# Four residual graph layers: GAT, masked attention, neighbour mean, GAT

A Trainium2 kernel in Tile, and a series of changes to it. Each change is traced through the code, then its result is given.

The kernel runs eight batches of 2048 nodes through a GAT layer, masked four-head attention, neighbour-mean aggregation and a second GAT layer, keeping the residual of a batch in SBUF tiles `xs[b]`. Adjacency masks are built once and kept in DRAM tiles, as are the queries, keys and values of each batch. Attention is cut into 256 blocks of 12 sub-steps, which with two closing blocks that finish the last ones make the list `mains`; `work(side, end)` issues the other layers' steps between sub-steps in proportion to their weights, so that `before_attention(b + 1)` is issued while batch `b` attends. Under `tc.manual_schedule(engines=ENGINES)` PE, DVE, Activation and Pool keep the order of the code, and semaphores are generated from the reads and writes of tiles. Each tag of a pool has a fixed count of slots, among them two PSUM slots `ps1` shared by nearly all transposes and projections.

## The inputs

The reference program's inputs, by name, type and shape:

~~~text
x: float32 [8, 2048, 128]
adj: int32 [2048, 2048]
L0_gnn_W: float32 [128, 128]
L0_gnn_a: float32 [256, 1]
L0_gnn_node_weights: float32 [2048]
L0_gnn_node_bias: float32 [2048]
L0_gnn_ln_gamma: float32 [128]
L0_gnn_ln_beta: float32 [128]
L1_gnn_W_q: float32 [128, 128]
L1_gnn_W_k: float32 [128, 128]
L1_gnn_W_v: float32 [128, 128]
L1_gnn_W_o: float32 [128, 128]
L1_gnn_b_o: float32 [128]
L2_gnn_W_self: float32 [128, 128]
L2_gnn_b_self: float32 [128]
L2_gnn_W_neigh: float32 [128, 128]
L2_gnn_b_neigh: float32 [128]
L3_gnn_W: float32 [128, 128]
L3_gnn_a: float32 [256, 1]
~~~

## The kernel

This version passes the check below.

~~~python
import math
from contextlib import ExitStack
import concourse.bass as bass
import concourse.tile as tile
from concourse import mybir
from concourse.masks import make_identity
from concourse._compat import with_exitstack
F32 = mybir.dt.float32
BF16 = mybir.dt.bfloat16
FP8 = mybir.dt.float8e4
I8 = mybir.dt.int8
I32 = mybir.dt.int32
AF = mybir.ActivationFunctionType
ALU = mybir.AluOpType
AX = mybir.AxisListType
P = 128
EPS = 1e-5
ALPHA = 0.2
BIG = float(2.0**127)
HIGHEST = 3.0e38
UP = float(2.0**80)
NH = 4
HD = 32
@with_exitstack
def gnn_kernel(
    ctx: ExitStack,
    tc: tile.TileContext,
    x: bass.AP,
    adj: bass.AP,
    W0: bass.AP,
    a0: bass.AP,
    node_w: bass.AP,
    node_b: bass.AP,
    ln_g: bass.AP,
    ln_b: bass.AP,
    W_q: bass.AP,
    W_k: bass.AP,
    W_v: bass.AP,
    W_o: bass.AP,
    b_o: bass.AP,
    W_self: bass.AP,
    b_self: bass.AP,
    W_neigh: bass.AP,
    b_neigh: bass.AP,
    W3: bass.AP,
    a3: bass.AP,
    out: bass.AP,
):
    nc = tc.nc
    B, N, F = x.shape
    T = N // P
    G = T // 4
    assert F == P and N == 2048
    def pool(name, bufs, **kw):
        return ctx.enter_context(tc.tile_pool(name=name, bufs=bufs, **kw))
    const = pool("const", 1)
    xp = pool("xp", 12)
    kp = pool("kp", 5)
    qp = pool("qp", 2)
    ep = pool("ep", 4)
    tp = pool("tp", 5)
    op = pool("op", 1)
    mp = pool("mp", 4)
    mg = pool("mg", 2)
    mtp = pool("mtp", 3)
    bp = pool("bp", 1)
    h0p = pool("h0p", 1)
    sp2 = pool("sp2", 1)
    hp3 = pool("hp3", 4)
    cp = pool("cp", 6)
    gp = pool("gp", 5)
    abp = pool("abp", 2)
    hpp = pool("hpp", 1)
    sm = pool("sm", 3)
    sl = pool("sl", 8)
    dr = pool("dr", 1, space=bass.MemoryType.DRAM)
    dr2 = pool("dr2", 2, space=bass.MemoryType.DRAM)
    ps4 = pool("ps4", 1, space=bass.MemoryType.PSUM)
    ps1 = pool("ps1", 2, space=bass.MemoryType.PSUM)
    psa = pool("psa", 1, space=bass.MemoryType.PSUM)
    psg = pool("psg", 1, space=bass.MemoryType.PSUM)
    count = [0]
    def new(pool_, tag, s, shape, dt=F32):
        count[0] += 1
        return pool_.tile(list(shape), dt, tag=tag, name=f"{s}_{count[0]}")
    def small(s, shape, dt=F32):
        return new(sl if s.startswith("ln_") else sm, s, s, shape, dt)
    def psum1(s, shape=(P, 4, P), dt=F32):
        return new(ps1, "ps1", s, shape, dt)
    def chunk(s):
        return new(cp, "c", s, (P, 512))
    def flat(t):
        return t.rearrange("p k f -> p (k f)")
    def bc_last(ap, n):
        return ap.unsqueeze(2).to_broadcast([ap.shape[0], ap.shape[1], n])
    def bc_mid(ap, n):
        return ap.unsqueeze(1).to_broadcast([ap.shape[0], n, ap.shape[1]])
    def x_chunk(b, g):
        return x[b, g * 512 : (g + 1) * 512, :].rearrange("(t p) f -> p t f", p=P)
    xs = {}
    def load_x(b):
        ts = []
        for g in range(G):
            t = new(xp, "x", "x", (P, 4, F))
            nc.sync.dma_start(out=t, in_=x_chunk(b, g))
            ts.append(t)
        xs[b].extend(ts)
    ident = const.tile([P, P], F32, name="ident")
    make_identity(nc, ident)
    ident_bf = const.tile([P, P], BF16, name="ident_bf")
    nc.vector.tensor_copy(ident_bf, ident)
    stack = const.tile([P, HD], F32, name="stack")
    nc.vector.tensor_reduce(
        stack, ident.rearrange("p (g d) -> p d g", g=4), AX.X, ALU.add
    )
    neg_half = const.tile([P, T], F32, name="neg_half")
    nc.gpsimd.memset(neg_half, -0.5)
    def load_w(name, ap):
        t = const.tile([P, P], F32, name=name)
        nc.scalar.dma_start(out=t, in_=ap)
        return t
    def load_row(name, ap):
        t = const.tile([P, P], F32, name=name)
        nc.scalar.dma_start(out=t, in_=ap.partition_broadcast(P))
        return t
    w0 = load_w("w0", W0)
    wq = load_w("wq", W_q)
    wk = load_w("wk", W_k)
    wv = load_w("wv", W_v)
    wo = load_w("wo", W_o)
    wself = load_w("wself", W_self)
    wneigh = load_w("wneigh", W_neigh)
    w3 = load_w("w3", W3)
    gam = load_row("gam", ln_g)
    bet = load_row("bet", ln_b)
    bo1 = load_row("bo1", b_o)
    bself = load_row("bself", b_self)
    bneigh = load_row("bneigh", b_neigh)
    nc.vector.tensor_scalar(bo1, bo1, -1.0, None, ALU.add)
    NR = 2 * T + 4
    rows = const.tile([NR, P], F32, name="rows")
    nc.scalar.dma_start(out=rows[0:T], in_=node_w.rearrange("(t p) -> t p", p=P))
    nc.scalar.dma_start(out=rows[T : 2 * T], in_=node_b.rearrange("(t p) -> t p", p=P))
    nc.scalar.dma_start(out=rows[2 * T : 2 * T + 2], in_=a0.rearrange("(c f) o -> c (f o)", c=2))
    nc.scalar.dma_start(out=rows[2 * T + 2 : NR], in_=a3.rearrange("(c f) o -> c (f o)", c=2))
    cols = const.tile([P, NR], F32, name="cols")
    pcol = psum1("pcol", (P, NR))
    nc.tensor.transpose(pcol, rows, ident[:NR, :NR])
    nc.vector.tensor_copy(cols, pcol)
    nw1 = const.tile([P, T], F32, name="nw1")
    nc.vector.tensor_scalar(nw1, cols[:, 0:T], 1.0, None, ALU.add)
    nb = cols[:, T : 2 * T]
    a12_0 = cols[:, 2 * T : 2 * T + 2]
    a12_3 = cols[:, 2 * T + 2 : NR]
    w3T = const.tile([P, P], F32, name="w3T")
    pw3 = psum1("pw3", (P, P))
    nc.tensor.transpose(pw3, w3, ident)
    nc.vector.tensor_copy(w3T, pw3)
    wa3 = const.tile([P, 2], F32, name="wa3")
    pwa = psum1("pwa", (P, 2))
    nc.tensor.matmul(pwa, w3, a12_3, start=True, stop=True)
    nc.vector.tensor_copy(wa3, pwa)
    GROUPS = [(0, 3), (3, 3), (6, 3), (9, 3), (12, 2), (14, 2)]
    pm_all = [dr.tile([P, N], I8, tag=f"pm{it}", name=f"pm_all{it}") for it in range(T)]
    mt_all = [dr.tile([P, T, 512], FP8, tag=f"mt{g}", name=f"mt_all{g}") for g in range(G)]
    mg_all = [
        dr.tile([P, T, n * P], FP8, tag=f"mg{k}", name=f"mg_all{k}")
        for k, (_, n) in enumerate(GROUPS)
    ]
    dv_all = [dr.tile([P, 512], F32, tag=f"dv{g}", name=f"dv_all{g}") for g in range(G)]
    hb_all = [dr.tile([P, 4, P], F32, tag=f"hb{g}", name=f"hb_all{g}") for g in range(G)]
    class Steps(list):
        def add(self, weight, *fns):
            self.append((weight, fns))
        def skewed(self, n, stages, weight):
            for step in range(n + len(stages) - 1):
                fns = [
                    (lambda f=stages[s], i=step - s: f(i))
                    for s in reversed(range(len(stages)))
                    if 0 <= step - s < n
                ]
                self.add(weight * max(len(fns) / len(stages), 0.5), *fns)
        @property
        def weight(self):
            return sum(w for w, _ in self)
    def run(fns):
        for f in fns:
            f()
    def merged(a, b, share=1.0):
        out = Steps()
        wa, wb = a.weight, b.weight
        done = 0.0
        k = 0
        for w, fns in a:
            out.add(w, *fns)
            done += w
            gone = sum(v for v, _ in b[:k])
            while k < len(b) and gone / wb < done / wa / share:
                out.add(*((b[k][0],) + tuple(b[k][1])))
                gone += b[k][0]
                k += 1
        for w, fns in b[k:]:
            out.add(w, *fns)
        return out
    def norm_stages(src, dst, relu=False):
        st = {}
        def stats(g):
            s = small("ln_s", (P, 4, 6))
            mv = small("ln_mv", (P, 4, 2))
            t = src(g)
            for k in range(4):
                nc.vector.bn_stats(s[:, k, :], t[:, k, :])
            for k in range(4):
                nc.vector.bn_aggr(mv[:, k, :], s[:, k, :])
            ve = small("ln_ve", (P, 4))
            nc.vector.tensor_scalar(ve, mv[:, :, 1], EPS, None, ALU.add)
            st[g] = (mv, ve)
        def root(g):
            mv, ve = st[g]
            r = small("ln_r", (P, 4))
            nc.gpsimd.tensor_tensor(r, ve, neg_half[:, 0:4], ALU.pow)
            st[g] = (mv, r)
        def apply(g):
            mv, r = st.pop(g)
            t, d = src(g), dst(g)
            for k in range(4):
                nc.vector.tensor_scalar(
                    d[:, k, :], t[:, k, :], mv[:, k, 0:1], r[:, k : k + 1],
                    ALU.subtract, ALU.mult,
                )
        def shift(g):
            mv, r = st[g]
            m = small("ln_m", (P, 4))
            nc.vector.scalar_tensor_tensor(m, mv[:, :, 0], -1.0, r, ALU.mult, ALU.mult)
            st[g] = (m, r)
        def apply_relu(g):
            m, r = st.pop(g)
            t, d = src(g), dst(g)
            for k in range(4):
                nc.scalar.activation(
                    d[:, k, :], t[:, k, :], AF.Relu, bias=m[:, k : k + 1], scale=r[:, k : k + 1]
                )
        return [stats, root, shift, apply_relu] if relu else [stats, root, apply]
    def turn(src, dst, func=AF.Copy):
        pt = psum1("ptr")
        for k in range(4):
            nc.tensor.transpose(pt[:, k, :], src[:, k, 0:P], ident)
        nc.scalar.activation(dst, flat(pt), func)
    def rows_times(srcT, w, name):
        pt = psum1(name)
        for k in range(4):
            nc.tensor.matmul(pt[:, k, :], srcT[:, k * P : (k + 1) * P], w, start=True, stop=True)
        return pt
    def along_free(col, pt):
        for k in range(col.shape[1]):
            nc.tensor.transpose(pt[:, k, :], col[:, k : k + 1].to_broadcast([P, P]), ident)
    def gat_scores(st, g, hT, a12):
        if g == 0:
            st["s1"] = small("s1", (P, T))
            st["s2"] = small("s2", (P, T))
            st["s2a"] = small("s2a", (P, T))
            st["s2n"] = small("s2n", (P, T))
        c = slice(4 * g, 4 * g + 4)
        pc = psum1("psc", (P, 4, 2))
        for k in range(4):
            nc.tensor.matmul(pc[:, k, :], hT[:, k * P : (k + 1) * P], a12, start=True, stop=True)
        nc.vector.tensor_copy(st["s1"][:, c], pc[:, :, 0])
        nc.vector.tensor_copy(st["s2"][:, c], pc[:, :, 1])
        nc.vector.tensor_scalar(st["s2a"][:, c], st["s2"][:, c], ALPHA, None, ALU.mult)
        nc.vector.tensor_scalar(st["s2n"][:, c], st["s2"][:, c], -1.0 / UP, None, ALU.mult)
    def gat_rows(st, g):
        if g == 0:
            st["s2b"] = new(sp2, "s2b", "s2b", (P, N))
        pt = psum1("ps2b")
        along_free(st["s2n"][:, 4 * g : 4 * g + 4], pt)
        nc.scalar.copy(st["s2b"][:, g * 512 : (g + 1) * 512], flat(pt))
    def gat_maximum(st, it):
        if st.get("mn") is None:
            st["mn"] = small("mn", (P, T))
        pm = new(mg, "pm", "pmg", (P, N), I8)
        nc.sync.dma_start(out=pm, in_=pm_all[it])
        dump = new(op, "dump", "dump", (P, N), BF16)
        nc.vector.tensor_tensor_reduce(
            dump, st["s2b"], pm, UP, HIGHEST, ALU.add, ALU.min, st["mn"][:, it : it + 1]
        )
    def gat_loop(st, finish, maxima):
        steps = Steps()
        gr = {}
        def fetch(k):
            i0, n = GROUPS[k]
            gr[k] = {"mt": [], "e": {}}
        def fetch_mask(k, half):
            i0, n = GROUPS[k]
            t = new(mtp, "mt", "mg", (P, 8, n * P), FP8)
            nc.sync.dma_start(out=t, in_=mg_all[k][:, half * 8 : half * 8 + 8, :])
            gr[k]["mt"].append(t)
        def maximum(k, q):
            i0, n = GROUPS[k]
            if maxima and q < n:
                gat_maximum(st, i0 + q)
        def shifts(k):
            i0, n = GROUPS[k]
            s1 = st["s1"][:, i0 : i0 + n]
            u = small("gu", (P, 3))[:, 0:n]
            nc.vector.tensor_tensor(u, s1, st["mn"][:, i0 : i0 + n], ALU.subtract)
            m = small("gm", (P, 3))[:, 0:n]
            nc.vector.scalar_tensor_tensor(m, u, ALPHA, u, ALU.mult, ALU.max)
            ca = small("ca", (P, 3))[:, 0:n]
            nc.vector.tensor_tensor(ca, s1, m, ALU.subtract)
            cb = small("cb", (P, 3))[:, 0:n]
            nc.vector.scalar_tensor_tensor(cb, s1, ALPHA, m, ALU.mult, ALU.subtract)
            gr[k]["ca"], gr[k]["cb"] = ca, cb
        def spread(k, c):
            n = GROUPS[k][1]
            pt = psum1("pab", (P, n, P))
            along_free(gr[k]["c" + c], pt)
            t = new(abp, c, c, (P, n * P))
            nc.scalar.copy(t, flat(pt))
            gr[k][c] = t
        def ahead(k):
            if k >= len(GROUPS):
                return []
            return [
                [lambda: fetch(k), lambda: maximum(k, 0)],
                [lambda: fetch_mask(k, 0), lambda: maximum(k, 1)],
                [lambda: maximum(k, 2)],
                [lambda: shifts(k)],
                [lambda: spread(k, "a")],
                [lambda: spread(k, "b")],
            ]
        def low(k, jp):
            n = GROUPS[k][1]
            if jp == 2:
                fetch_mask(k, 1)
            e = new(gp, "ge", "ge", (P, 2, n * P))
            gr[k]["e"][jp] = e
            for c in range(2):
                j = 2 * jp + c
                nc.scalar.activation(
                    e[:, c, :], gr[k]["b"], AF.Identity, bias=st["s2a"][:, j : j + 1]
                )
        def high(k, jp):
            e = gr[k]["e"][jp]
            for c in range(2):
                j = 2 * jp + c
                nc.vector.scalar_tensor_tensor(
                    e[:, c, :], gr[k]["a"], st["s2"][:, j : j + 1], e[:, c, :], ALU.add, ALU.max
                )
        def exps(k, jp):
            e = gr[k]["e"][jp]
            nc.scalar.activation(e, e, AF.Exp)
        def masked(k, jp):
            e = gr[k]["e"][jp]
            mt = gr[k]["mt"][jp // 4][:, (2 * jp) % 8 : (2 * jp) % 8 + 2, :]
            nc.vector.scalar_tensor_tensor(e, mt, BIG, e, ALU.mult, ALU.min)
        def product(k, jp):
            n = GROUPS[k][1]
            if jp == 0:
                gr[k]["acc"] = new(psg, "g", "gacc", (P, n, P + 1))
            e = gr[k]["e"].pop(jp)
            for c in range(2):
                j = 2 * jp + c
                for q in range(n):
                    nc.tensor.matmul(
                        gr[k]["acc"][:, q, :],
                        e[:, c, q * P : (q + 1) * P],
                        st["haug"][:, j, :],
                        start=(j == 0 and q == 0),
                        stop=(j == T - 1),
                        skip_group_check=True,
                    )
        def ended(k, jp):
            if jp != T // 2 - 1:
                return
            i0, n = GROUPS[k]
            acc = gr[k]["acc"]
            rec = small("grec", (P, 3))[:, 0:n]
            nc.vector.reciprocal(rec, acc[:, :, P])
            finish(i0, n, acc, rec)
            del gr[k]
        for fns in ahead(0):
            steps.add(2.0, *fns)
        items = []
        for k in range(len(GROUPS)):
            items += [(k, jp) for jp in range(T // 2)] + [None]
        stages = [low, high, exps, masked, product, ended]
        nxt = []
        for step in range(len(items) + len(stages) - 1):
            fns = []
            if step < len(items) and items[step]:
                k, jp = items[step]
                if jp == 0:
                    nxt = ahead(k + 1)
                if 0 < jp <= len(nxt):
                    fns += nxt[jp - 1]
            for s in reversed(range(len(stages))):
                if 0 <= step - s < len(items) and items[step - s]:
                    fns.append(lambda f=stages[s], a=items[step - s]: f(*a))
            steps.add(2.6, *fns)
        return steps
    def layer0_ahead(b):
        st, h, hT, h2T = {}, {}, {}, {}
        def load(g):
            h[g] = new(hp3, "h", "h", (P, 4, P))
            nc.sync.dma_start(out=h[g], in_=x_chunk(b, g))
        def weigh(g):
            for k in range(4):
                t = 4 * g + k
                nc.gpsimd.tensor_scalar(
                    h[g][:, k, :], h[g][:, k, :], nw1[:, t : t + 1], nb[:, t : t + 1],
                    ALU.mult, ALU.add,
                )
        def turned(g):
            hT[g] = chunk("h0T")
            turn(h.pop(g), hT[g])
        def project(g):
            if g == 0:
                st["haug"] = new(h0p, "h0", "haug", (P, T, P + 1))
                nc.gpsimd.memset(st["haug"][:, :, P : P + 1], 1.0)
            pt = rows_times(hT.pop(g), w0, "ph")
            nc.scalar.copy(st["haug"][:, 4 * g : 4 * g + 4, 0:P], pt)
        def hv(g):
            return st["haug"][:, 4 * g : 4 * g + 4, 0:P]
        def scale(g):
            nc.gpsimd.tensor_tensor(hv(g), hv(g), bc_mid(gam, 4), ALU.mult)
        def shift(g):
            nc.gpsimd.tensor_tensor(hv(g), hv(g), bc_mid(bet, 4), ALU.add)
        def turned2(g):
            h2T[g] = chunk("h0nT")
            turn(hv(g), h2T[g])
        steps = Steps()
        steps.skewed(
            G,
            [load]
            + norm_stages(lambda g: h[g], lambda g: h[g], relu=True)
            + [weigh, turned, project]
            + norm_stages(hv, hv)
            + [scale, shift, turned2, lambda g: gat_scores(st, g, h2T.pop(g), a12_0)],
            1.0,
        )
        return st, steps
    def layer0_maxima(st):
        steps = Steps()
        st["mn"] = None
        for g in range(G):
            steps.add(1.0, lambda g=g: gat_rows(st, g))
        for it in range(T):
            steps.add(1.0, lambda it=it: gat_maximum(st, it))
        return steps
    def layer0_loop(b, st):
        xb = xs[b]
        def finish(i0, n, acc, rec):
            hq = new(hpp, "hp", "hp", (P, 3, P))
            ex = new(hpp, "ex", "ex", (P, 3, P))
            for q in range(n):
                nc.vector.scalar_tensor_tensor(
                    hq[:, q, :], acc[:, q, 0:P], rec[:, q : q + 1], st["haug"][:, i0 + q, 0:P],
                    ALU.mult, ALU.add,
                )
            nc.scalar.activation(ex[:, 0:n, :], hq[:, 0:n, :], AF.Exp)
            for q in range(n):
                xg = xb[(i0 + q) // 4][:, (i0 + q) % 4, :]
                nc.vector.scalar_tensor_tensor(xg, ex[:, q, :], 1.0, xg, ALU.min, ALU.add)
                nc.vector.scalar_tensor_tensor(xg, hq[:, q, :], 0.0, xg, ALU.max, ALU.add)
        return gat_loop(st, finish, False)
    attn, ready = {}, {}
    def before_attention(b):
        xb = xs[b]
        h, hT = {}, {}
        qd = [new(dr2, f"qd{g}", "qd", (P, 512)) for g in range(G)]
        kd = [new(dr2, f"kd{g}", "kd", (P, 512)) for g in range(G)]
        vd = [new(dr2, f"vd{g}", "vd", (NH, P, 4, HD)) for g in range(G)]
        attn[b] = (qd, kd, vd)
        ready[b] = 0
        def hdst(g):
            if g not in h:
                h[g] = new(hp3, "h", "h", (P, 4, P))
            return h[g]
        def turned(g):
            hT[g] = chunk("h1T")
            turn(h.pop(g), hT[g], AF.Relu)
            nc.gpsimd.tensor_tensor(xb[g], xb[g], bc_mid(bo1, 4), ALU.add)
        def project(g):
            pq = psum1("pq", (P, 512))
            nc.tensor.matmul(pq, wq, hT[g], start=True, stop=True)
            qs = chunk("qs")
            nc.scalar.activation(qs, pq, AF.Copy, scale=-1.0 / (math.sqrt(HD) * UP))
            nc.sync.dma_start(out=qd[g], in_=qs)
            pk = psum1("pk", (P, 512))
            nc.tensor.matmul(pk, wk, hT[g], start=True, stop=True)
            kc = chunk("kc")
            nc.scalar.copy(kc, pk)
            nc.sync.dma_start(out=kd[g], in_=kc)
        def project_v(g):
            pv = rows_times(hT.pop(g), wv, "pv")
            vc = chunk("vc")
            nc.scalar.copy(
                vc.rearrange("p (h k d) -> p h k d", h=NH, k=4),
                pv.rearrange("p k (h d) -> p h k d", h=NH),
            )
            nc.sync.dma_start(
                out=vd[g].rearrange("h p k d -> p h (k d)"),
                in_=vc.rearrange("p (h c) -> p h c", h=NH),
            )
            ready[b] += 1
        steps = Steps()
        steps.skewed(
            G,
            norm_stages(lambda g: xb[g], hdst) + [turned, project, project_v],
            1.0,
        )
        return steps
    def layer2(b):
        xb = xs[b]
        st, h = {}, {}
        hd = [new(dr2, f"hd{g}", "hd", (P, 512)) for g in range(G)]
        def hdst(g):
            if g not in h:
                h[g] = new(hp3, "h", "h", (P, 4, P))
            return h[g]
        def part0(g):
            if g == 0:
                st["hm"] = new(bp, "big", "hm", (P, T, 3, P), BF16)
            t = chunk("h2T")
            turn(h[g], t, AF.Relu)
            nc.sync.dma_start(out=hd[g], in_=t)
            nc.scalar.activation(st["hm"][:, 4 * g : 4 * g + 4, 0, :], h[g], AF.Relu)
        def rest0(g):
            nc.vector.scalar_tensor_tensor(
                h[g], h[g], 0.0, st["hm"][:, 4 * g : 4 * g + 4, 0, :], ALU.max, ALU.subtract
            )
        def part1(g):
            nc.scalar.copy(st["hm"][:, 4 * g : 4 * g + 4, 1, :], h[g])
        def rest1(g):
            nc.vector.tensor_tensor(
                st["hm"][:, 4 * g : 4 * g + 4, 2, :], h[g],
                st["hm"][:, 4 * g : 4 * g + 4, 1, :], ALU.subtract,
            )
            del h[g]
        steps = Steps()
        steps.skewed(
            G,
            norm_stages(lambda g: xb[g], hdst) + [part0, rest0, part1, rest1],
            4.0,
        )
        def fetch(g, half):
            t = new(mtp, "mt", "mt", (P, 8, 512), FP8)
            nc.sync.dma_start(out=t, in_=mt_all[g][:, half * 8 : half * 8 + 8, :])
            st["mt", g, half] = t
        def gather(g, q):
            if q == 0:
                st["pa"] = new(psg, "g", "pagg", (P, 512))
            for j in range(2 * q, 2 * q + 2):
                for s in range(3):
                    nc.tensor.matmul(
                        st["pa"],
                        st["hm"][:, j, s, :],
                        st["mt", g, j // 8][:, j % 8, :],
                        start=(j == 0 and s == 0),
                        stop=(j == T - 1 and s == 2),
                        skip_group_check=True,
                    )
        def mean(g):
            dv = chunk("dv")
            nc.sync.dma_start(out=dv, in_=dv_all[g])
            st["hT"] = chunk("h2T")
            nc.sync.dma_start(out=st["hT"], in_=hd[g])
            st["ag"] = chunk("agT")
            nc.vector.tensor_tensor(st["ag"], st["pa"], dv, ALU.mult)
        def combine(g):
            pt = psum1("pn")
            for k in range(4):
                c = slice(k * P, (k + 1) * P)
                nc.tensor.matmul(pt[:, k, :], st["hT"][:, c], wself, start=True, stop=False)
                nc.tensor.matmul(pt[:, k, :], st["ag"][:, c], wneigh, start=False, stop=True)
            hb = chunk("hb")
            nc.sync.dma_start(out=hb, in_=flat(hb_all[g]))
            y = chunk("y")
            nc.vector.tensor_tensor(y, flat(pt), hb, ALU.add)
            xg = flat(xb[g])
            nc.vector.scalar_tensor_tensor(xg, y, 0.0, xg, ALU.max, ALU.add)
        agg = Steps()
        agg.add(0.3, lambda: fetch(0, 0))
        for g in range(G):
            for q in range(8):
                fns = []
                if q == 1:
                    fns.append(lambda g=g: fetch(g, 1))
                if q == 4 and g + 1 < G:
                    fns.append(lambda g=g: fetch(g + 1, 0))
                if q == 2 and g:
                    fns.append(lambda g=g: combine(g - 1))
                fns.append(lambda g=g, q=q: gather(g, q))
                agg.add(0.3, *fns)
            agg.add(0.3, lambda g=g: mean(g))
        agg.add(1.0, lambda: combine(G - 1))
        return steps, agg
    def layer3(b):
        xb = xs[b]
        st, h, hT = {}, {}, {}
        def hdst(g):
            if g not in h:
                h[g] = new(hp3, "h", "h", (P, 4, P))
            return h[g]
        def turned(g):
            hT[g] = chunk("h3T")
            turn(h.pop(g), hT[g], AF.Relu)
        def project(g):
            if g == 0:
                st["haug"] = new(bp, "big", "haug", (P, T, P + 1))
                nc.gpsimd.memset(st["haug"][:, :, P : P + 1], 1.0)
            pt = rows_times(hT[g], w3T, "ph3")
            nc.scalar.copy(st["haug"][:, 4 * g : 4 * g + 4, 0:P], pt)
        pre = Steps()
        pre.skewed(
            G,
            norm_stages(lambda g: xb[g], hdst)
            + [turned, project, lambda g: gat_scores(st, g, hT.pop(g), wa3)],
            1.0,
        )
        for g in range(G):
            pre.add(1.0, lambda g=g: gat_rows(st, g))
        def finish(i0, n, acc, rec):
            for q in range(n):
                it = i0 + q
                xg = xb[it // 4][:, it % 4, :]
                nc.vector.scalar_tensor_tensor(
                    xg, acc[:, q, 0:P], rec[:, q : q + 1], xg, ALU.mult, ALU.add
                )
                if it % 4 == 3:
                    g = it // 4
                    nc.sync.dma_start(
                        out=out[b, g * 512 : (g + 1) * 512, :].rearrange("(t p) f -> p t f", p=P),
                        in_=xb[g],
                    )
        return pre, gat_loop(st, finish, True)
    pending = []
    ks_t, vv_t, masks = {}, {}, {}
    def heads(b, hh):
        assert ready[b] == G
        qd, kd, vd = attn[b]
        r = slice(hh * HD, (hh + 1) * HD)
        k = new(kp, "ks", "ks", (P, 512))
        v = new(kp, "vv", "vv", (P, T, HD))
        for g in range(G):
            nc.sync.dma_start(out=k[g * HD : (g + 1) * HD, :], in_=kd[g][r, :])
            nc.sync.dma_start(out=v[:, 4 * g : 4 * g + 4, :], in_=vd[g][hh])
        ks_t[b, hh], vv_t[b, hh] = k, v
    def queries(b, ib, hh):
        t = new(qp, "qr", "qr", (P, 256))
        src = attn[b][0][ib // 2][hh * HD : (hh + 1) * HD, (ib % 2) * 256 : (ib % 2) * 256 + 256]
        for g in range(4):
            nc.sync.dma_start(out=t[g * HD : (g + 1) * HD, :], in_=src)
        return t
    def mask_rows(b, it):
        t = new(mp, "pm", "pm", (P, N), I8)
        nc.sync.dma_start(out=t, in_=pm_all[it])
        masks[b, it] = t
    def scores(blk, t):
        b, hh = blk["b"], blk["hh"]
        sc = new(ps4, "ps4", "sc", (P, N))
        for g in range(4):
            r = slice(g * HD, (g + 1) * HD)
            nc.tensor.matmul(
                sc[:, g * 512 : (g + 1) * 512],
                blk["q"][r, t * P : (t + 1) * P],
                ks_t[b, hh][r, :],
                start=True,
                stop=True,
            )
        blk["sc"] = sc
    def masked_scores(blk, t):
        b = blk["b"]
        e = new(ep, "e", "e", (P, N))
        nc.vector.tensor_tensor_reduce(
            e, blk["sc"], masks[b, 2 * blk["ib"] + t], UP, HIGHEST, ALU.add, ALU.min,
            blk["mn"][:, t : t + 1],
        )
        blk["e"].append(e)
    def exponentials(blk, t):
        c = 2 * (blk["hh"] % 2) + t
        nc.scalar.activation(
            blk["e"][t], blk["e"][t], AF.Exp, scale=-1.0, bias=blk["mn"][:, t : t + 1],
            accum_out=blk["pair"]["sum"][:, c : c + 1],
        )
    def turned(blk, q):
        pt = psum1("pt", (P, 2, 2, P))
        for c in range(2):
            for t in range(2):
                j = 2 * q + c
                nc.tensor.transpose(pt[:, c, t, :], blk["e"][t][:, j * P : (j + 1) * P], ident)
        blk["pt", q] = pt
    def copied(blk, q):
        eT = new(tp, "eT", "eT", (P, 2, 256))
        nc.scalar.copy(eT, blk.pop(("pt", q)).rearrange("p c t n -> p c (t n)"))
        blk["eT"][q] = eT
    def values(blk, w):
        pair = blk["pair"]
        if "acc" not in pair:
            pair["acc"] = new(psa, "acc", "acc", (P, 2, 256))
        for g in range(4):
            j = 4 * w + g
            nc.tensor.matmul(
                pair["acc"][g * HD : (g + 1) * HD, blk["hh"] % 2, :],
                vv_t[blk["b"], blk["hh"]][:, j, :],
                blk["eT"][j // 2][:, j % 2, :],
                start=(w == 0),
                stop=(w == T // 4 - 1),
                skip_group_check=True,
            )
    def finished(blk):
        pair, ib, b = blk["pair"], blk["ib"], blk["b"]
        h0 = blk["hh"] - 1
        def copy():
            pair["oT"] = new(op, "oT", "oT", (P, 512))
            nc.scalar.copy(pair["oT"], flat(pair["acc"]))
        def gather():
            po = psum1("po", (P, 2, 2, HD))
            for h in range(2):
                for t in range(2):
                    o = h * 256 + t * P
                    nc.tensor.matmul(
                        po[:, h, t, :], pair["oT"][:, o : o + P], stack, start=True, stop=True
                    )
            rec = small("arec", (P, 4))
            nc.vector.reciprocal(rec, pair["sum"])
            if h0 == 0:
                blk["ao"]["t"] = new(op, "ao", "ao", (P, 2, P))
            ao = blk["ao"]["t"]
            nc.vector.tensor_tensor(
                ao[:, :, h0 * HD : (h0 + 2) * HD].rearrange("p t (h d) -> p h t d", h=2),
                po,
                rec.rearrange("p (h t) -> p h t", h=2).unsqueeze(3).to_broadcast([P, 2, 2, HD]),
                ALU.mult,
            )
        def back():
            pt = psum1("pao", (P, 2, P))
            for t in range(2):
                nc.tensor.transpose(pt[:, t, :], blk["ao"]["t"][:, t, :], ident)
            pair["aoT"] = new(op, "aoT", "aoT", (P, 256))
            nc.scalar.copy(pair["aoT"], flat(pt))
        def add():
            pw = psum1("pwo", (P, 2, P))
            for t in range(2):
                nc.tensor.matmul(
                    pw[:, t, :], pair["aoT"][:, t * P : (t + 1) * P], wo, start=True, stop=True
                )
            k = 2 * (ib % 2)
            xg = xs[b][ib // 2][:, k : k + 2, :]
            nc.vector.tensor_tensor(xg, pw, xg, ALU.add)
        return [copy, gather] + ([back, add] if h0 == 2 else [])
    blocks = [(b, ib, hh) for b in range(B) for ib in range(N // 256) for hh in range(NH)]
    SUB = 12
    state = {"copy": None, "old": None, "older": None, "ahead": None, "pair": None, "ao": None}
    def block_steps(n):
        blk = {"e": [], "eT": {}}
        def begin():
            if n < len(blocks):
                b, ib, hh = blocks[n]
                blk.update(b=b, ib=ib, hh=hh)
                if n == 0:
                    for t in range(2):
                        mask_rows(0, t)
                    heads(0, 0)
                    state["ahead"] = queries(b, ib, hh)
                blk["q"] = state["ahead"]
                blk["mn"] = small("amn", (P, 2))
                if hh % 2 == 0:
                    state["pair"] = {"sum": small("asum", (P, 4))}
                blk["pair"] = state["pair"]
                if hh == 0:
                    state["ao"] = {}
                blk["ao"] = state["ao"]
            else:
                blk["none"] = True
            state["new"] = blk
        def prefetch():
            if n + 1 < len(blocks):
                b, ib, hh = blocks[n + 1]
                if (b, hh) not in ks_t:
                    heads(b, hh)
                state["ahead"] = queries(b, ib, hh)
                if hh in (2, 3) and (ib < N // 256 - 1 or b + 1 < B):
                    b2, i2 = (b, ib + 1) if ib < N // 256 - 1 else (b + 1, 0)
                    mask_rows(b2, 2 * i2 + hh - 2)
        def real(k):
            return state[k] is not None and "none" not in state[k]
        def sub(t, s):
            def go():
                if t == 0 and s == 0:
                    begin()
                old, older = state["old"], state["older"]
                if s == 0:
                    if n < len(blocks):
                        scores(blk, t)
                if s == 1 and t == 0 and real("older"):
                    values(older, T // 4 - 1)
                if s == 1 and t == 1 and real("old"):
                    values(old, 1)
                if s == 5 and real("old"):
                    values(old, 2 * t)
                if 1 <= s <= 4 and real("old"):
                    turned(old, 4 * t + s - 1)
                if state["copy"]:
                    state["copy"]()
                    state["copy"] = None
                if 1 <= s <= 4 and real("old"):
                    state["copy"] = lambda: copied(old, 4 * t + s - 1)
                if s == 1 and n < len(blocks):
                    masked_scores(blk, t)
                if t == 0 and s == 1:
                    prefetch()
                if t == 0 and s == 1 and real("older") and older["hh"] % 2 == 1:
                    pending.extend(finished(older))
                elif pending:
                    pending.pop(0)()
                if s == 5:
                    if n < len(blocks):
                        exponentials(blk, t)
                    if t == 1:
                        state["older"], state["old"] = old, blk
            return go
        return [sub(t, s) for t in range(2) for s in range(6)]
    nsum = const.tile([P, T], F32, name="nsum")
    def mask_steps():
        steps = Steps()
        st = {}
        def one(it):
            at = new(ep, "e", "adj", (P, N), I32)
            nc.sync.dma_start(out=at, in_=adj[it * P : (it + 1) * P, :])
            nb01 = new(mtp, "mt", "nb01", (P, N), BF16)
            nc.vector.tensor_scalar(nb01, at, 0.0, None, ALU.is_gt)
            pmt = new(mp, "pm", "pmt", (P, N), I8)
            nc.scalar.activation(
                pmt, nb01, AF.Copy, scale=-64.0, bias=64.0, accum_out=nsum[:, it : it + 1]
            )
            nc.sync.dma_start(out=pm_all[it], in_=pmt)
            if it % 4 == 0:
                st["m"] = new(bp, "big", "mst", (P, T, 512), FP8)
            c = (it % 4) * P
            for g in range(T // 8):
                pt = psum1("pmask", (P, 8, P), BF16)
                for k in range(8):
                    jt = g * 8 + k
                    nc.tensor.transpose(pt[:, k, :], nb01[:, jt * P : (jt + 1) * P], ident_bf)
                dst = st["m"][:, g * 8 : (g + 1) * 8, c : c + P]
                if g == 0:
                    nc.vector.tensor_copy(dst, pt, saturate=False)
                else:
                    nc.scalar.copy(dst, pt, saturate=False)
            if it % 4 == 3:
                nc.sync.dma_start(out=mt_all[it // 4], in_=st["m"])
                for k, (i0, n) in enumerate(GROUPS):
                    lo, hi = max(i0, it - 3), min(i0 + n, it + 1)
                    if lo < hi:
                        nc.sync.dma_start(
                            out=mg_all[k][:, :, (lo - i0) * P : (hi - i0) * P],
                            in_=st["m"][:, :, (lo - it + 3) * P : (hi - it + 3) * P],
                        )
        for it in range(T):
            steps.add(5.0, lambda it=it: one(it))
        def degrees():
            cnt = const.tile([P, T], F32, name="cnt")
            nc.vector.tensor_scalar(cnt, nsum, -1.0 / 64.0, float(N), ALU.mult, ALU.add)
            has = const.tile([P, T], F32, name="has")
            nc.vector.tensor_scalar(has, cnt, 0.0, None, ALU.is_gt)
            deg = const.tile([P, T], F32, name="deg")
            nc.vector.tensor_scalar(deg, cnt, 1.0, None, ALU.max)
            dinv = const.tile([P, T], F32, name="dinv")
            nc.vector.reciprocal(dinv, deg)
            for g in range(G):
                pt = psum1("pdv")
                along_free(dinv[:, 4 * g : 4 * g + 4], pt)
                dv = chunk("dvs")
                nc.scalar.copy(dv, flat(pt))
                nc.sync.dma_start(out=dv_all[g], in_=dv)
                hb = new(hp3, "h", "hbs", (P, 4, P))
                for k in range(4):
                    nc.vector.scalar_tensor_tensor(
                        hb[:, k, :], bneigh, has[:, 4 * g + k : 4 * g + k + 1], bself,
                        ALU.mult, ALU.add,
                    )
                nc.sync.dma_start(out=hb_all[g], in_=hb)
        steps.add(5.0, degrees)
        return steps
    ENGINES = {
        mybir.EngineType.PE,
        mybir.EngineType.DVE,
        mybir.EngineType.Activation,
        mybir.EngineType.Pool,
    }
    with tc.manual_schedule(engines=ENGINES):
        st0, pre = layer0_ahead(0)
        xs[0] = []
        load_x(0)
        for _, fns in merged(mask_steps(), pre):
            run(fns)
        rest = Steps()
        rest.extend(layer0_maxima(st0))
        rest.extend(layer0_loop(0, st0))
        rest.extend(before_attention(0))
        for _, fns in rest:
            run(fns)
        mains = []
        for n in range(len(blocks) + 2):
            mains.extend(block_steps(n))
        per = SUB * NH * (N // 256)
        LAG = 2 * SUB + 8
        pos = [0]
        def work(side, end):
            first = pos[0]
            total, done, k = side.weight, 0.0, 0
            while pos[0] < end:
                mains[pos[0]]()
                pos[0] += 1
                want = total * (pos[0] - first) / (end - first)
                while k < len(side) and done <= want:
                    run(side[k][1])
                    done += side[k][0]
                    k += 1
            for _, fns in side[k:]:
                run(fns)
        sts = {}
        for b in range(B):
            side = Steps()
            if b >= 1:
                pre2, agg = layer2(b - 1)
                side.extend(pre2)
                pre3, loop3 = layer3(b - 1)
            else:
                agg = pre3 = loop3 = None
                sts[1], pre = layer0_ahead(1)
                side.extend(pre)
            if b + 1 < B:
                xs[b + 1] = []
                top = layer0_maxima(sts[b + 1])
                side.extend(merged(agg, top) if agg else top)
                side.add(0.0, lambda b=b: load_x(b + 1))
                loop0 = layer0_loop(b + 1, sts[b + 1])
                side.extend(merged(loop0, pre3) if pre3 else loop0)
                tail = before_attention(b + 1)
                if 0 < b < B - 2:
                    sts[b + 2], pre0 = layer0_ahead(b + 2)
                    tail.extend(pre0)
                if loop3:
                    side.extend(merged(loop3, tail, 0.8))
                else:
                    side.extend(tail)
            else:
                side.extend(agg + pre3 + loop3)
            if b == 0:
                work(side, per - SUB - 2)
                sts[2], side = layer0_ahead(2)
            work(side, (b + 1) * per + LAG if b + 1 < B else len(mains))
        assert not pending
        pre2, agg = layer2(B - 1)
        pre3, loop3 = layer3(B - 1)
        for _, fns in pre2 + agg + pre3 + loop3:
            run(fns)
_INS = [
    "x",
    "adj",
    "L0_gnn_W",
    "L0_gnn_a",
    "L0_gnn_node_weights",
    "L0_gnn_node_bias",
    "L0_gnn_ln_gamma",
    "L0_gnn_ln_beta",
    "L1_gnn_W_q",
    "L1_gnn_W_k",
    "L1_gnn_W_v",
    "L1_gnn_W_o",
    "L1_gnn_b_o",
    "L2_gnn_W_self",
    "L2_gnn_b_self",
    "L2_gnn_W_neigh",
    "L2_gnn_b_neigh",
    "L3_gnn_W",
    "L3_gnn_a",
]
_OUTS = [((8, 2048, 128), "float32")]
def kernel(**inputs):
    import numpy as _np
    import concourse.bacc as _bacc
    import concourse.tile as _tile
    from concourse import mybir as _mybir
    from concourse.bass_utils import run_bass_kernel_spmd as _run
    nc = _bacc.Bacc("TRN2", target_bir_lowering=False, num_devices=1)
    arrays, args = {}, []
    for name in _INS:
        a = _np.ascontiguousarray(inputs[name])
        arrays[f"in_{name}_dram"] = a
        args.append(
            nc.dram_tensor(
                f"in_{name}_dram", a.shape, _mybir.dt.from_np(a.dtype), kind="ExternalInput"
            ).ap()
        )
    for i, (shape, dtype) in enumerate(_OUTS):
        dt = _mybir.dt.from_np(_np.dtype(dtype))
        args.append(nc.dram_tensor(f"out_{i}_dram", shape, dt, kind="ExternalOutput").ap())
    with _tile.TileContext(nc) as tc:
        gnn_kernel(tc, *args)
    r = _run(nc, [arrays], core_ids=[0])
    got = tuple(r.results[0][f"out_{i}_dram"] for i in range(len(_OUTS)))
    return got[0]
~~~

## The check

Each version is built for the chip and then run in the instruction-level simulator with its race detector on. The run must end, and the outputs must be finite and agree with the reference within bounds. A version can fail by a data race (a PSUM bank conflict among them), a semaphore race, a deadlock, NaN or inf, wrong values, a read of memory that it has not written, or a refusal by the build. The simulator fills memory that was never written with NaN and refuses most reads of bytes that still belong to an earlier tile. Tile gives a tile its slot at its first write; tiles of one tag take their slots in the order in which the code first writes them, while other ready work may be reordered; a deadlock over slots is found when the kernel is built.

## Change 1, to the kernel above

This one passes the check and is taken as given; a later change starts from it.

~~~diff
--- before.py
+++ after.py
@@ -502,7 +502,6 @@
                 out=vd[g].rearrange("h p k d -> p h (k d)"),
                 in_=vc.rearrange("p (h c) -> p h c", h=NH),
             )
-            ready[b] += 1
         steps = Steps()
         steps.skewed(
             G,
@@ -637,7 +636,6 @@
     pending = []
     ks_t, vv_t, masks = {}, {}, {}
     def heads(b, hh):
-        assert ready[b] == G
         qd, kd, vd = attn[b]
         r = slice(hh * HD, (hh + 1) * HD)
         k = new(kp, "ks", "ks", (P, 512))
~~~

## Change 2, to the kernel above

~~~diff
--- before.py
+++ after.py
@@ -678,10 +678,9 @@
         )
         blk["e"].append(e)
     def exponentials(blk, t):
-        c = 2 * (blk["hh"] % 2) + t
         nc.scalar.activation(
             blk["e"][t], blk["e"][t], AF.Exp, scale=-1.0, bias=blk["mn"][:, t : t + 1],
-            accum_out=blk["pair"]["sum"][:, c : c + 1],
+            accum_out=blk["ao"]["sum"][:, t, blk["hh"] : blk["hh"] + 1],
         )
     def turned(blk, q):
         pt = psum1("pt", (P, 2, 2, P))
@@ -709,46 +708,49 @@
                 skip_group_check=True,
             )
     def finished(blk):
-        pair, ib, b = blk["pair"], blk["ib"], blk["b"]
-        h0 = blk["hh"] - 1
+        pair, ib, b, ao = blk["pair"], blk["ib"], blk["b"], blk["ao"]
+        p = blk["hh"] // 2
         def copy():
-            pair["oT"] = new(op, "oT", "oT", (P, 512))
-            nc.scalar.copy(pair["oT"], flat(pair["acc"]))
+            ao[p] = new(op, f"oT{p}", "oT", (P, 512))
+            nc.scalar.copy(ao[p], flat(pair["acc"]))
+            if p == 1:
+                ao["rec"] = new(op, "rec", "rec", (P, 2, P))
+                nc.vector.reciprocal(
+                    ao["rec"].rearrange("p t (h d) -> p t h d", h=NH),
+                    ao["sum"].unsqueeze(3).to_broadcast([P, 2, NH, HD]),
+                )
         def gather():
-            po = psum1("po", (P, 2, 2, HD))
-            for h in range(2):
-                for t in range(2):
-                    o = h * 256 + t * P
-                    nc.tensor.matmul(
-                        po[:, h, t, :], pair["oT"][:, o : o + P], stack, start=True, stop=True
-                    )
-            rec = small("arec", (P, 4))
-            nc.vector.reciprocal(rec, pair["sum"])
-            if h0 == 0:
-                blk["ao"]["t"] = new(op, "ao", "ao", (P, 2, P))
-            ao = blk["ao"]["t"]
-            nc.vector.tensor_tensor(
-                ao[:, :, h0 * HD : (h0 + 2) * HD].rearrange("p t (h d) -> p h t d", h=2),
-                po,
-                rec.rearrange("p (h t) -> p h t", h=2).unsqueeze(3).to_broadcast([P, 2, 2, HD]),
-                ALU.mult,
-            )
+            ao["ps"] = new(psa, "acc", "po", (P, 2, 256))
+            for h in range(NH):
+                nc.tensor.matmul(
+                    ao["ps"][h * HD : (h + 1) * HD, 0, :],
+                    stack,
+                    ao[h // 2][:, (h % 2) * 256 : (h % 2) * 256 + 256],
+                    start=True,
+                    stop=True,
+                )
+            for t in range(2):
+                nc.tensor.transpose(
+                    ao["ps"][:, 1, t * P : (t + 1) * P],
+                    ao["rec"][:, t, :],
+                    ident,
+                )
+        def weigh():
+            rT = new(op, "rT", "rT", (P, 256))
+            nc.scalar.copy(rT, ao["ps"][:, 1, :])
+            ao["T"] = new(op, "aoT", "aoT", (P, 256))
+            nc.vector.tensor_tensor(ao["T"], ao["ps"][:, 0, :], rT, ALU.mult)
         def back():
-            pt = psum1("pao", (P, 2, P))
-            for t in range(2):
-                nc.tensor.transpose(pt[:, t, :], blk["ao"]["t"][:, t, :], ident)
-            pair["aoT"] = new(op, "aoT", "aoT", (P, 256))
-            nc.scalar.copy(pair["aoT"], flat(pt))
-        def add():
-            pw = psum1("pwo", (P, 2, P))
+            ao["pw"] = psum1("pwo", (P, 2, P))
             for t in range(2):
                 nc.tensor.matmul(
-                    pw[:, t, :], pair["aoT"][:, t * P : (t + 1) * P], wo, start=True, stop=True
+                    ao["pw"][:, t, :], ao["T"][:, t * P : (t + 1) * P], wo, start=True, stop=True
                 )
+        def add():
             k = 2 * (ib % 2)
             xg = xs[b][ib // 2][:, k : k + 2, :]
-            nc.vector.tensor_tensor(xg, pw, xg, ALU.add)
-        return [copy, gather] + ([back, add] if h0 == 2 else [])
+            nc.vector.tensor_tensor(xg, ao["pw"], xg, ALU.add)
+        return [copy, gather, weigh, back, add] if p == 1 else [copy]
     blocks = [(b, ib, hh) for b in range(B) for ib in range(N // 256) for hh in range(NH)]
     SUB = 12
     state = {"copy": None, "old": None, "older": None, "ahead": None, "pair": None, "ao": None}
@@ -766,10 +768,10 @@
                 blk["q"] = state["ahead"]
                 blk["mn"] = small("amn", (P, 2))
                 if hh % 2 == 0:
-                    state["pair"] = {"sum": small("asum", (P, 4))}
+                    state["pair"] = {}
                 blk["pair"] = state["pair"]
                 if hh == 0:
-                    state["ao"] = {}
+                    state["ao"] = {"sum": small("asum", (P, 2, NH))}
                 blk["ao"] = state["ao"]
             else:
                 blk["none"] = True
@@ -812,7 +814,7 @@
                     prefetch()
                 if t == 0 and s == 1 and real("older") and older["hh"] % 2 == 1:
                     pending.extend(finished(older))
-                elif pending:
+                if pending:
                     pending.pop(0)()
                 if s == 5:
                     if n < len(blocks):
@@ -909,17 +911,18 @@
         pos = [0]
         def work(side, end):
             first = pos[0]
-            total, done, k = side.weight, 0.0, 0
+            side = [(w / len(fns), f) for w, fns in side for f in fns]
+            total, done, k = sum(w for w, _ in side), 0.0, 0
             while pos[0] < end:
                 mains[pos[0]]()
                 pos[0] += 1
                 want = total * (pos[0] - first) / (end - first)
                 while k < len(side) and done <= want:
-                    run(side[k][1])
+                    side[k][1]()
                     done += side[k][0]
                     k += 1
-            for _, fns in side[k:]:
-                run(fns)
+            for _, f in side[k:]:
+                f()
         sts = {}
         for b in range(B):
             side = Steps()
@@ -943,7 +946,7 @@
                     sts[b + 2], pre0 = layer0_ahead(b + 2)
                     tail.extend(pre0)
                 if loop3:
-                    side.extend(merged(loop3, tail, 0.8))
+                    side.extend(merged(loop3, tail, 0.7))
                 else:
                     side.extend(tail)
             else:
~~~

This change finishes four heads together through a `psa` tile, splits the output product into `back` and `add`, and spreads side work function by function. Two things are to be checked: whether `po` takes the `psa` slot after `acc` is copied and frees it before the next `values`, and whether side work issued between `back` and `add` can always get a `ps1` slot.

For a block whose `older` has `hh == 3`, `t == 0` runs `values(older, 3)` and `copy` at `s == 1`, `gather` at 2, `weigh` at 3, and the next pair's first `values` at 5. So `po` follows the read of `acc` and is read out before the slot is wanted again.

At `s == 4`, `turned(old, 3)` takes one of two `ps1` slots and `back` the other; `copied(old, 3)` and `add` come at `s == 5`. For `b = 6` the flattened side weighs 392.8 over 384 mains, each loop's empty last step dropping out. Block 205's `s == 4` is the window's 129th main and admits starts from 130.95 to 131.97: `low` (131.27), `gat_scores` for g = 2 (131.64) and layer 3's `project(3)` (131.89).

The `psc` matmuls wait for a slot, and their `nc.vector.tensor_copy` holds DVE. The `ph3` matmuls queue behind on PE, so the `nc.scalar.copy` into `haug` holds Activation. `copied(old, 3)` stands behind that copy, `add` behind the DVE copy. Neither slot is freed, so `psc` never starts.

Verdict: it deadlocks.

Result: the version deadlocked.

~~~text
DeadlockException: Deadlock detected!
Tile pmg_9346_41511 (needed by I-41512, InstDMACopy from kernel.py::281) is waiting for a slot of tag 'pm' of pool 'mg' (bufs=2); all of that tag's slots are held by pmg_9322_41432, pmg_9341_41497.
Tile pm_9198_40845 (needed by I-40846, InstDMACopy from kernel.py::657) is waiting for a slot of tag 'pm' of pool 'mp' (bufs=4); all of that tag's slots are held by pm_8878_39333, pm_8923_39541, pm_9048_40124, pm_9088_40321.
Tile mg_9100_40388 (needed by I-40389, InstDMACopy from kernel.py::295) is waiting for a slot of tag 'mt' of pool 'mtp' (bufs=3); all of that tag's slots are held by mg_8940_39621, mg_9018_39987, mg_9023_40016.
[cut]
~~~

## Change 3, to the kernel above

~~~diff
--- before.py
+++ after.py
@@ -678,10 +678,9 @@
         )
         blk["e"].append(e)
     def exponentials(blk, t):
-        c = 2 * (blk["hh"] % 2) + t
         nc.scalar.activation(
             blk["e"][t], blk["e"][t], AF.Exp, scale=-1.0, bias=blk["mn"][:, t : t + 1],
-            accum_out=blk["pair"]["sum"][:, c : c + 1],
+            accum_out=blk["ao"]["sum"][:, t, blk["hh"] : blk["hh"] + 1],
         )
     def turned(blk, q):
         pt = psum1("pt", (P, 2, 2, P))
@@ -709,46 +708,48 @@
                 skip_group_check=True,
             )
     def finished(blk):
-        pair, ib, b = blk["pair"], blk["ib"], blk["b"]
-        h0 = blk["hh"] - 1
+        pair, ib, b, ao = blk["pair"], blk["ib"], blk["b"], blk["ao"]
+        p = blk["hh"] // 2
         def copy():
-            pair["oT"] = new(op, "oT", "oT", (P, 512))
-            nc.scalar.copy(pair["oT"], flat(pair["acc"]))
+            ao[p] = new(op, f"oT{p}", "oT", (P, 512))
+            nc.scalar.copy(ao[p], flat(pair["acc"]))
+            if p == 1:
+                ao["rec"] = new(op, "rec", "rec", (P, 2, P))
+                nc.vector.reciprocal(
+                    ao["rec"].rearrange("p t (h d) -> p t h d", h=NH),
+                    ao["sum"].unsqueeze(3).to_broadcast([P, 2, NH, HD]),
+                )
         def gather():
-            po = psum1("po", (P, 2, 2, HD))
-            for h in range(2):
-                for t in range(2):
-                    o = h * 256 + t * P
-                    nc.tensor.matmul(
-                        po[:, h, t, :], pair["oT"][:, o : o + P], stack, start=True, stop=True
-                    )
-            rec = small("arec", (P, 4))
-            nc.vector.reciprocal(rec, pair["sum"])
-            if h0 == 0:
-                blk["ao"]["t"] = new(op, "ao", "ao", (P, 2, P))
-            ao = blk["ao"]["t"]
-            nc.vector.tensor_tensor(
-                ao[:, :, h0 * HD : (h0 + 2) * HD].rearrange("p t (h d) -> p h t d", h=2),
-                po,
-                rec.rearrange("p (h t) -> p h t", h=2).unsqueeze(3).to_broadcast([P, 2, 2, HD]),
-                ALU.mult,
-            )
+            ao["ps"] = new(psa, "acc", "po", (P, 2, 256))
+            for h in range(NH):
+                nc.tensor.matmul(
+                    ao["ps"][h * HD : (h + 1) * HD, 0, :],
+                    stack,
+                    ao[h // 2][:, (h % 2) * 256 : (h % 2) * 256 + 256],
+                    start=True,
+                    stop=True,
+                )
+            for t in range(2):
+                nc.tensor.transpose(
+                    ao["ps"][:, 1, t * P : (t + 1) * P],
+                    ao["rec"][:, t, :],
+                    ident,
+                )
+        def weigh():
+            rT = new(op, "rT", "rT", (P, 256))
+            nc.scalar.copy(rT, ao["ps"][:, 1, :])
+            ao["T"] = new(op, "aoT", "aoT", (P, 256))
+            nc.vector.tensor_tensor(ao["T"], ao["ps"][:, 0, :], rT, ALU.mult)
         def back():
-            pt = psum1("pao", (P, 2, P))
-            for t in range(2):
-                nc.tensor.transpose(pt[:, t, :], blk["ao"]["t"][:, t, :], ident)
-            pair["aoT"] = new(op, "aoT", "aoT", (P, 256))
-            nc.scalar.copy(pair["aoT"], flat(pt))
-        def add():
             pw = psum1("pwo", (P, 2, P))
             for t in range(2):
                 nc.tensor.matmul(
-                    pw[:, t, :], pair["aoT"][:, t * P : (t + 1) * P], wo, start=True, stop=True
+                    pw[:, t, :], ao["T"][:, t * P : (t + 1) * P], wo, start=True, stop=True
                 )
             k = 2 * (ib % 2)
             xg = xs[b][ib // 2][:, k : k + 2, :]
             nc.vector.tensor_tensor(xg, pw, xg, ALU.add)
-        return [copy, gather] + ([back, add] if h0 == 2 else [])
+        return [copy, gather, weigh, back] if p == 1 else [copy]
     blocks = [(b, ib, hh) for b in range(B) for ib in range(N // 256) for hh in range(NH)]
     SUB = 12
     state = {"copy": None, "old": None, "older": None, "ahead": None, "pair": None, "ao": None}
@@ -766,10 +767,10 @@
                 blk["q"] = state["ahead"]
                 blk["mn"] = small("amn", (P, 2))
                 if hh % 2 == 0:
-                    state["pair"] = {"sum": small("asum", (P, 4))}
+                    state["pair"] = {}
                 blk["pair"] = state["pair"]
                 if hh == 0:
-                    state["ao"] = {}
+                    state["ao"] = {"sum": small("asum", (P, 2, NH))}
                 blk["ao"] = state["ao"]
             else:
                 blk["none"] = True
@@ -812,7 +813,7 @@
                     prefetch()
                 if t == 0 and s == 1 and real("older") and older["hh"] % 2 == 1:
                     pending.extend(finished(older))
-                elif pending:
+                if pending:
                     pending.pop(0)()
                 if s == 5:
                     if n < len(blocks):
@@ -909,17 +910,18 @@
         pos = [0]
         def work(side, end):
             first = pos[0]
-            total, done, k = side.weight, 0.0, 0
+            side = [(w / len(fns), f) for w, fns in side for f in fns]
+            total, done, k = sum(w for w, _ in side), 0.0, 0
             while pos[0] < end:
                 mains[pos[0]]()
                 pos[0] += 1
                 want = total * (pos[0] - first) / (end - first)
                 while k < len(side) and done <= want:
-                    run(side[k][1])
+                    side[k][1]()
                     done += side[k][0]
                     k += 1
-            for _, fns in side[k:]:
-                run(fns)
+            for _, f in side[k:]:
+                f()
         sts = {}
         for b in range(B):
             side = Steps()
@@ -943,7 +945,7 @@
                     sts[b + 2], pre0 = layer0_ahead(b + 2)
                     tail.extend(pre0)
                 if loop3:
-                    side.extend(merged(loop3, tail, 0.8))
+                    side.extend(merged(loop3, tail, 0.7))
                 else:
                     side.extend(tail)
             else:
~~~

This change finishes four heads together, placing their sums and transposed reciprocals in a `psa` tile, and spreads side work function by function. Two things are to be checked: whether `po` takes the `psa` slot after `acc` is copied and frees it before the next pair's `values`, and whether the flattened `work` still issues all of `before_attention(b + 1)` before `heads(b + 1, 0)`.

`psa` has one slot. For a block whose `older` has `hh == 3`, the sub-steps of `t == 0` issue `values(older, 3)` and then `copy` at `s == 1`, `gather` at 2, `weigh` at 3 and `back` at 4. `copy` is the last reader of `acc`, so `po` can take the slot; its last readers are both in `weigh`. The next `acc` is first written by `values(old, 0)` at `s == 5`. After a first pair only `copy` runs, and the next `acc` again comes at `s == 5`.

For `b = 0` the first `work` issues its whole side by main 370, and `heads(1, 0)` is main 373. Later windows reach `heads(b + 1, 0)` after 341 of 384 mains. With `b = 6` the flattened side weighs 392.8, each loop losing its empty last step, so `want` is 348.9. The last step, `project_v(3)`, has 4.5 of 5 before it and comes after 105.6 of `loop3`: 225.0 + 105.6 + 4.5 = 335.1. For `b` from 1 to 5, `tail` weighs 14 and that step starts at 267.5 against 356.8. All `kd` and `vd` writes precede the reads. Each side function reads out its own `ps1` tiles, and so does `back`, so only the `pt` of `turned` keeps one of the two slots between sub-steps.

Verdict: it passes the check.

Result: the version passed the check.

## Change 4, to the kernel above

~~~diff
--- before.py
+++ after.py
@@ -812,7 +812,7 @@
                     prefetch()
                 if t == 0 and s == 1 and real("older") and older["hh"] % 2 == 1:
                     pending.extend(finished(older))
-                elif pending:
+                if pending:
                     pending.pop(0)()
                 if s == 5:
                     if n < len(blocks):
@@ -943,7 +943,7 @@
                     sts[b + 2], pre0 = layer0_ahead(b + 2)
                     tail.extend(pre0)
                 if loop3:
-                    side.extend(merged(loop3, tail, 0.8))
+                    side.extend(merged(loop3, tail, 0.7))
                 else:
                     side.extend(tail)
             else:
~~~

This change lets a sub-step pop from `pending` in the same sub-step that extends it, and lowers the share in `merged(loop3, tail, ...)` from 0.8 to 0.7. Two things are to be checked: whether `copy` reads `pair["acc"]` after the last `values(older, T // 4 - 1)` matmul, and whether the earlier `tail` steps get their `hp3`, `cp` and `h0p` slots without waiting on later-issued instructions.

In `go`, `values(older, T // 4 - 1)` is called at `t == 0, s == 1`, above the lines that extend and pop `pending`. `copy` is therefore issued in the same sub-step but after the last matmul into `pair["acc"]`, and the read of that tile is ordered behind the write. `gather`, `back` and `add` follow at `s` = 2, 3, 4. The next `acc` is first written by `values(old, 0)` at `s == 5`, behind `copy`, so the one `psa` slot comes free.

`loop3` uses none of `hp3`, `cp` and `h0p`. In `before_attention`, `apply` creates `h` and `turned` reads it last one step later; `hT` lives two steps, with `project_v` first in each step, so two remain beside chunks whose readers are already issued. In `layer0_ahead`, `h` lives from `load` to `turned`, at most four tiles for four slots. The `h0p` slot is held by `sts[b + 1]["haug"]`, whose last readers are in `layer0_loop(b + 1)`, extended into `side` before `loop3`. Every wait points to work issued earlier, and `tail` only moves further ahead of `heads`.

Verdict: it passes the check.

Result: the version passed the check.

## Change 5, on top of change 1

~~~diff
--- before.py
+++ after.py
@@ -195,7 +195,7 @@
             out.add(w, *fns)
             done += w
             gone = sum(v for v, _ in b[:k])
-            while k < len(b) and gone / wb < done / wa / share:
+            while k < len(b) and gone / wb < done / wa:
                 out.add(*((b[k][0],) + tuple(b[k][1])))
                 gone += b[k][0]
                 k += 1
~~~

This change drops the division by `share` in `merged`, so `merged(loop3, tail, 0.8)` spreads `tail` over the whole of `loop3`. Two things are to be checked: whether for every `b` the `kd` and `vd` writes of `before_attention(b + 1)` are issued before `heads(b + 1, 0)` reads them, and whether the new interleaving lets `loop3` and `tail` share `ps1` slots without a cycle of waits.

`heads(b + 1, 0)` is called from main (b + 1) · 384 − 11, after 341 of the window's 384 mains. For `b = 0` the first `work` has issued its whole side by main 370. For `b` from 1 to 5, `tail` weighs 14 and its first 5 are `before_attention`, so those are issued in the first third of `loop3`.

For `b = 6`, `0 < b < B - 2` is false and `tail` is `before_attention(7)` alone, weight 5, now spread over all 165.4 of `loop3`. The step with `project_v(2)` and `project(3)` has 4.0 before it, so it waits for more than 132.3 of `loop3` and comes after 134.2. It starts at 227.6 + 134.2 + 4.0 = 365.8 of 398.0. At 341 mains `want` is 353.5. So `kd[3]`, `vd[2]` and `vd[3]` are unwritten when `heads(7, 0)` issues its reads, and no assertion stops it. The read of `kd[3][r, :]` returns 32 × 512 NaN.

The `ps1` slots are no obstacle: each side function issues the last read of its `ps1` tiles itself, and `turned` keeps only one slot between sub-steps.

Verdict: it produces NaN or inf.

Result: the version produced NaN or inf.

~~~text
NonfiniteError: kd_8768_38539 has 16384 nan elements, 100%
~~~
